# A change to a kernel

A Trainium2 kernel in raw Bass. Each change is traced through the code before it is run; then its result is given, and at the end why.

## The inputs

From the reference program:

~~~python
kernel_name = 'mk_adaln_d2_jaxref_r8_752cd1'
~~~

The reference program's inputs, by name, type and shape:

~~~text
L0_attn_x: float32 [4, 256, 256]
L0_attn_Wq: float32 [256, 2048]
L0_attn_Wk: float32 [256, 2048]
L0_attn_Wv: float32 [256, 2048]
L0_attn_Wz: float32 [256, 2048]
L0_attn_Wa: float32 [256, 16]
L0_attn_Wb: float32 [256, 16]
L0_attn_conv_q_w: float32 [2048, 4]
L0_attn_conv_k_w: float32 [2048, 4]
L0_attn_conv_v_w: float32 [2048, 4]
L0_attn_norm_w: float32 [2048]
L0_attn_Wout: float32 [2048, 256]
L0_ffn_lut: float32 [16]
L0_ffn_gate_idx: int32 [688, 256]
L0_ffn_up_idx: int32 [688, 256]
L0_ffn_down_idx: int32 [256, 688]
L0_c: float32 [4, 256]
L0_wmod: float32 [256, 1536]
L1_attn_wq_codes: float32 [256, 2048]
L1_attn_wq_scales: float32 [8, 2048]
L1_attn_bq: float32 [2048]
L1_attn_wk_codes: float32 [256, 2048]
L1_attn_wk_scales: float32 [8, 2048]
L1_attn_bk: float32 [2048]
L1_attn_wv_codes: float32 [256, 2048]
L1_attn_wv_scales: float32 [8, 2048]
L1_attn_bv: float32 [2048]
L1_attn_wo_codes: float32 [2048, 256]
L1_attn_wo_scales: float32 [64, 256]
L1_attn_bo: float32 [256]
L1_ffn_norm_w: float32 [256]
L1_ffn_gate_w: float32 [32, 256]
L1_ffn_w13: float32 [32, 256, 256]
L1_ffn_w2: float32 [32, 128, 256]
L1_ffn_shared_gate_w: float32 [256, 128]
L1_ffn_shared_up_w: float32 [256, 128]
L1_ffn_shared_down_w: float32 [128, 256]
L1_c: float32 [4, 256]
L1_wmod: float32 [256, 1536]
~~~

## The kernel

This version passes the check below. Parts that the changes do not touch are left out, as marked.

~~~python
from contextlib import ExitStack
import concourse.bass as bass
from concourse import mybir
ALU = mybir.AluOpType
ACT = mybir.ActivationFunctionType
AX = mybir.AxisListType
F32 = mybir.dt.float32
F32R = mybir.dt.float32r
I32 = mybir.dt.int32
U32 = mybir.dt.uint32
P = 128
B, S, D = 4, 256, 256
T = B * S
KC = D // P
# ... lines 15 to 21 stand in the diff
LUTC = 2 * UPC + MT * D
LW = LUTC // H
LPRE, LPOST = 2 * LW, 6 * LW
# ... lines 25 to 30 left out
EW = 3 * D
SCALE = float(HD) ** -0.5
assert LW * H == LUTC and HD == P
C_ID, C_ONE, C_INV, C_STRICT, C_MASK, C_SEAM, C_COS, C_SIN, C_IOTA, C_TOK = 0, 128, 256, 384, 512, 640, 643, 899, 1155, 1187
C_SEL = 1195
C_ALL = C_SEL + 4 * NT - 1
M_CW, M_NW, M_WBA, M_BQKV, M_BO, M_RMS, M_GW = 0, 192, 208, 272, 320, 322, 324
M_ALL = 324 + KC * E
def build(nc, a, out, b_rows, code_rows):
    ctx = ExitStack()
    named = {}
    def sg(name):
        if name not in named:
            named[name] = ctx.enter_context(nc.semaphore(name))
        return named[name]
    def norm(tag, step, k=KC - 1):
        order = [t for t in ("n0", "r0", "n1", "n2", "n3", "n4")
                 if t not in {"mean": "r0 n4", "centred": "r0 n4", "scaled": "r0 n4", "out": "r0 n4", "sq": "r0", "var": "r0", "rows": "r0", "rows_sb": "r0"}
# ... lines 49 to 52 left out
    def sb(name, cols, dt=F32):
        return ctx.enter_context(nc.sbuf_tensor(name, [P, cols], dt))[:, :]
# ... lines 55 to 58 left out
    with ctx:
        psum = ctx.enter_context(nc.psum_tensor("psum", [P, 8 * 512], F32))[:, :]
        def bank(i, n=512):
            return psum[:, i * 512:i * 512 + n]
        x_t, h_t = sb("x_t", KC * T), sb("h_t", KC * T)
        cst, par_in = sb("cst", C_ALL), sb("par_in", M_ALL)
# ... lines 65 to 71 stand in the diff
        used = [0]
        def few(n):
            v = small[:, used[0]:used[0] + n]
            used[0] += n
            assert used[0] <= 640
            return v
        mod = [few(6 * KC * B), few(6 * KC * B)]
# ... lines 79 to 85 stand in the diff
        nmax, rsum, rinv = few(8), few(8), few(8)
        lut, lut_step = few(LUT), few(PAIRS)
        a_star = few(2)
        ARENA = 24832
        arena, arena_r = twice("arena", ARENA)
        G, halves = twice("G", H * T)
        def carve(*sizes, base=0, of=arena):
            o, v = base, []
            for n in sizes:
                v.append(of[:, o:o + n])
                o += n
# ... lines 97 to 115 stand in the diff
        p0, p1 = carve(512, 512, base=10 * T)
        pt_h, pt_l = carve(4 * 512, 4 * 512, base=11 * T, of=arena_r)
        code, scl, w10, w11 = carve(QKV, QKV, QKV, QKV, base=15 * T)
        wqh0, wqh1, wql0, wql1 = carve(QK, QK, QK, QK, base=15 * T + 4 * QKV, of=arena_r)
        (wo_c,) = carve(H * D, base=15 * T + 4 * QKV + 4 * QK)
        (wo_s,) = carve(H * D, base=9 * T)
# ... lines 122 to 124 left out
        (xr, we0, we1, cb0, cb1, sg0, sg1, aa0, aa1, ov, code_t, oh, lg, ex, mk, eqs, pos, tot, m8, mi, mif) = carve(
            KC * T, EW, EW, T, T, T, T, T, T, T, T, NT * E, NT * E, NT * E, NT * E, NT * E, NT * E, NT * E,
            NT * 8, NT * 8, NT * 8, base=5 * T)
# ... lines 128 to 136 left out
        def by_batch(v):
            return v.rearrange("p (b s) -> p b s", b=B)
        def by_tile(v, n=P):
            return v.rearrange("p (i t) -> p i t", t=n)
        def over_cols(v, n):
            return v.unsqueeze(2).broadcast_to([P, v.shape[1], n])
        def over_tiles(v, n):
            return v.unsqueeze(1).broadcast_to([P, n, v.shape[1]])
        def modv(l, w, k, b):
            c = (w * KC + k) * B + b
# ... lines 147 to 149 left out
        def mean_pe(pe, tag, changed=None):
            for k in range(KC):
                if changed is not None:
                    pe.wait_ge(sg("x_new"), KC * changed + k + 1)
                for n in range(2):
                    i = nc.tensor.matmul(bank(n), inv_d, x_t[:, k * T + n * 512:k * T + n * 512 + 512],
                                         start=(k == 0), stop=(k == KC - 1))
            i.then_inc(norm(tag, "mean")[0], 1)
        def select(i):
            return cst[:, C_SEL + 2 * NT - 1 - i:C_SEL + 4 * NT - 1 - i]
        def var_pe(pe, tag):
            for k in range(KC):
                pe.wait_ge(*norm(tag, "sq", k))
                for t in range(NT):
                    i = nc.tensor.matmul(bank(2)[0:2 * NT, 0:P], select(t), ln_sq[:, k * T + t * P:k * T + t * P + P],
                                         start=(t == 0 and k == 0), stop=(t == NT - 1 and k == KC - 1))
            i.then_inc(norm(tag, "rows")[0], 1)
            pe.wait_ge(*norm(tag, "rows_sb"))
# ... lines 168 to 178 left out
        def centre_dve(dve, tag):
            dve.wait_ge(*norm(tag, "mean"))
            for k in range(KC):
                nc.vector.tensor_tensor(chunk(ln_c, k), chunk(x_t, k), psum[:, 0:T], ALU.subtract)\
                    .then_inc(norm(tag, "centred")[0], 1)
        def stat_dve(dve, tag, eps):
            dve.wait_ge(*norm(tag, "rows"))
            nc.vector.tensor_copy(ln_b[0:2 * NT, 0:P], bank(2)[0:2 * NT, 0:P]).then_inc(norm(tag, "rows_sb")[0], 1)
            dve.wait_ge(*norm(tag, "var"))
            nc.vector.tensor_scalar(stat, bank(3)[:, 0:NT], 1.0 / D, eps, ALU.mult, ALU.add).then_inc(norm(tag, "stat")[0], 1)
        def diag_dve(dve, tag):
            dve.wait_ge(*norm(tag, "rstd"))
            nc.vector.tensor_tensor(by_tile(ln_b), over_tiles(ident, NT), over_cols(rstd, P), ALU.mult)\
# ... lines 192 to 195 left out
        def modulate_dve(dve, tag, l, w_shift, w_scale):
            dve.wait_ge(*norm(tag, "spread"))
            for k in range(KC):
                nc.vector.tensor_tensor(chunk(ln_c, k), chunk(ln_c, k), psum[:, 4 * 512:4 * 512 + T], ALU.mult)\
                    .then_inc(norm(tag, "scaled")[0], 1)
            for k in range(KC):
                dve.wait_ge(*norm(tag, "scaled", k))
                for b in range(B):
                    c = slice(k * T + b * S, k * T + b * S + S)
                    i = nc.vector.tensor_scalar(h_t[:, c], ln_c[:, c], modv(l, w_scale, k, b), modv(l, w_shift, k, b),
                                                ALU.mult, ALU.add)
# ... lines 207 to 216 left out
        def residual_dve(dve, done, l, w, y, k):
            for b in range(B):
                c = slice(k * T + b * S, k * T + b * S + S)
                i = nc.vector.scalar_tensor_tensor(x_t[:, c], y[:, c], modv(l, w, k, b), x_t[:, c], ALU.mult, ALU.add)
            i.then_inc(sg(done), 1)
        def lut_cols(c):
            return c * LC, min(LC, LUTC - c * LC)
        def lut_bit(k, n):
# ... lines 225 to 234 stand in the diff
            with eng.Fori(1, H // 2) as i:
                turn(2 * i, i, 0, (1, 2, 3))
                turn(2 * i + 1, i, 1, (1, 2, 3))
# ... lines 238 to 246 left out
        def since(h, n):
            return not isinstance(h, int) or h >= n
# ... lines 249 to 251 left out
        def _(sp):
# ... lines 253 to 255 left out
            sp.dma_start(cst, a["cst"]).then_inc(sg("in_cst"), 16)
# ... lines 257 to 259 left out
            sp.dma_start(lut, a["lut"].broadcast_to([P, LUT])).then_inc(sg("in_lut"), 16)
# ... lines 261 to 265 left out
            sp.dma_start(lut_idx[:, LUTC - LPOST:LUTC], a["idx_post"]).then_inc(sg("in_idx"), 16)
            sp.wait_ge(sg("ba_sb"), 1)
            sp.dma_start(b_rows, ba_sb[0:H, :]).then_inc(sg("b_rows"), 16)
# ... lines 269 to 276 stand in the diff
                    sp.wait_ge(sg("a0_conv_" + s), 3 * h + 3)
                    sp.dma_start(sw[s][0:64, :], c_[s][64:128, :]).then_inc(sg("a0_sw_" + s), 16)
                    sp.dma_start(sw[s][64:128, :], c_[s][0:64, :]).then_inc(sg("a0_sw_" + s), 16)
# ... lines 280 to 284 left out
            with sp.Fori(1, H // 2 - 1) as i:
                turn(2 * i, i, 0, True)
                turn(2 * i + 1, i, 1, True)
# ... lines 288 to 293 stand in the diff
            def load1(h):
                sp.dma_start(code, a["qkv_codes"][h]).then_inc(sg("a1_code"), 16)
                for g in range(4):
                    sp.dma_start(scl[32 * g:32 * g + 32, :], a["qkv_scales"][h][g:g + 1, :].broadcast_to([32, QKV]))\
# ... lines 298 to 300 left out
            for g in range(4):
                sp.dma_start(wo_s[32 * g:32 * g + 32, :], a["wo_scales"][g:g + 1, :].broadcast_to([32, H * D]))\
# ... lines 303 to 306 left out
            def load_up(e, par):
                sp.dma_start(we[par][:, 0:2 * D], a["w_moe"][e][:, 0:2 * D]).then_inc(sg(f"moe_w13_{par}"), 16)
            def load_down(e, par):
                sp.dma_start(we[par][:, 2 * D:EW], a["w_moe"][e][:, 2 * D:EW]).then_inc(sg(f"moe_w2_{par}"), 16)
            def load_code(e, par):
                sp.dma_start(code_b[par], code_rows[bass.ds(e, 1), :].broadcast_to([P, T])).then_inc(sg(f"moe_c{par}"), 16)
# ... lines 313 to 343 left out
        def _(pe):
            def modulation(l):
                pe.wait_ge(sg("silu_c"), 2)
                pe.wait_ge(sg(f"in_wmod{l}"), 16)
                for f in range(6 * KC):
                    for k in range(KC):
                        i = nc.tensor.matmul(bank(6 + l)[:, f * B:f * B + B],
                                             wmod[l][:, k * 6 * D + f * P:k * 6 * D + f * P + P],
                                             ct[l][:, k * B:k * B + B], start=(k == 0), stop=(k == KC - 1))
                i.then_inc(sg("mod_ps"), 1)
            pe.wait_ge(sg("in_x"), 16)
            pe.wait_ge(sg("in_cst"), 16)
# ... lines 356 to 366 left out
            for n in range(2):
                for k in range(KC):
                    i = nc.tensor.matmul(bank(4 + n)[0:2 * H, :], par_in[:, M_WBA + k * 2 * H:M_WBA + (k + 1) * 2 * H],
# ... lines 370 to 372 left out
            for t in range(NT):
                i = nc.tensor.transpose(bank(6)[:, t * 2 * H:t * 2 * H + 2 * H], ba_sb[:, t * P:t * P + P],
                                        ident[0:2 * H, 0:2 * H])
            i.then_inc(sg("ba_ps"), 1)
            def project(dst, w, rows, n_w=KC):
                for n in range(2):
                    for k in range(n_w):
                        i = nc.tensor.matmul(dst[0:rows, n * 512:n * 512 + 512], w(k),
                                             h_t[:, k * T + n * 512:k * T + n * 512 + 512],
                                             start=(k == 0), stop=(k == n_w - 1))
                return i
            def turn(h, hh, par, st):
                def w(j, k):
                    return wh[par][:, (j * KC + k) * P:(j * KC + k) * P + P]
                if 1 in st:
                    pe.wait_ge(sg(f"a0_w{par}"), 16 * (hh + 1))
                    if since(h, 1):
                        pe.wait_ge(sg("a0_silu_v"), h)
                    if since(h, 2):
                        pe.wait_ge(sg("a0_v_tok"), h - 1)
                    project(slot(0), lambda k: w(0, k), P).then_inc(sg("a0_q"), 1)
                if 2 in st:
                    pe.wait_ge(sg("a0_rows_sb"), h)
                    if since(h, 2):
                        pe.wait_ge(sg("a0_ssq_s"), h - 1)
                    nc.tensor.transpose(bank(7)[:, P:2 * P], rows_sb, ident)\
                        .then_inc(sg("a0_ssqT"), 1)
                if 3 in st:
# ... lines 401 to 407 stand in the diff
                        pe.wait_ge(sg("a0_silu_z"), h)
                    if since(h, 2):
# ... lines 410 to 417 stand in the diff
                    if since(h, 2):
# ... lines 419 to 429 stand in the diff
                        for k in range(KC):
                            i = nc.tensor.matmul(slot(1)[:, t * P:t * P + P], h_t[:, k * T + t * P:k * T + t * P + P],
                                                 w(3, k), start=(k == 0), stop=(k == KC - 1))
                    i.then_inc(sg("a0_z"), 1)
                if 2 in st:
                    pe.wait_ge(sg("a0_conv_v"), 3 * h)
                    pe.wait_ge(sg("a0_silu_v"), evens(h))
                    for i in range(NT):
                        t = nc.tensor.transpose(slot(0)[:, i * P:i * P + P], cv[1 - par][:, i * P:i * P + P], ident)
                    t.then_inc(sg("a0_vT"), 1)
                if 1 in st:
                    for j, s in enumerate("qk"):
                        pe.wait_ge(sg("a0_sq_" + s), h + 1)
                        if since(h, 1) and j == 0:
                            pe.wait_ge(sg("a0_ssq_s"), h)
                        for i in range(NT):
                            n = j * NT + i
                            m = nc.tensor.matmul(bank(7)[0:2 * NT, 0:P], select(n), sqr[s][:, i * P:i * P + P],
                                                 start=(n == 0), stop=(n == 2 * NT - 1))
                    m.then_inc(sg("a0_ssq"), 1)
                if 2 in st:
                    pe.wait_ge(sg("a0_A"), h)
                    pe.wait_ge(sg("a0_v_tok"), h)
# ... lines 453 to 463 stand in the diff
            pe.wait_ge(sg("in_wout"), 16)
            pe.wait_ge(sg("a0_gT_sb"), H)
            pe.wait_ge(sg("a0_sqo"), H)
            def out_project(w, between=lambda: None):
                for m in range(KC):
                    for n in range(2):
                        for h in range(H):
                            i = nc.tensor.matmul(bank(2 * m + n), w[:, h * D + m * P:h * D + m * P + P],
# ... lines 472 to 475 left out
            out_project(wout, lambda: spread_pe(pe, "r0"))
# ... lines 477 to 479 left out
            def down(m):
                r = min(P, INTER - m * P)
                pe.wait_ge(sg("f_h"), m + 1)
                for o in range(KC):
                    for n in range(2):
                        i = nc.tensor.matmul(bank(4 + 2 * o + n), lut_w[0:r, 2 * UPC + m * D + o * P:2 * UPC + m * D + o * P + P],
                                             hsb[m % 2][0:r, n * 512:n * 512 + 512], start=(m == 0), stop=(m == MT - 1))
                    i.then_inc(sg("f_down"), 1)
            for m in range(MT):
# ... lines 489 to 491 left out
                project(slot(0), lambda k: lut_w[:, k * INTER + m * P:k * INTER + m * P + r], r).then_inc(sg("f_g"), 1)
                if m:
                    pe.wait_ge(sg("f_h"), m)
                project(slot(1), lambda k: lut_w[:, UPC + k * INTER + m * P:UPC + k * INTER + m * P + r], r)\
# ... lines 496 to 508 left out
            def turn1(h, hh, par, st):
                old = 1 - par
                def w(j, k):
                    return w1[par][:, (j * KC + k) * P:(j * KC + k) * P + P]
# ... lines 513 to 536 left out
                if 1 in st:
# ... lines 538 to 540 left out
                    project_by_halves(slot(0), par, 0).then_inc(sg("a1_q"), 1)
# ... lines 542 to 546 left out
                if 1 in st:
# ... lines 548 to 551 left out
                    project_by_halves(slot(1), par, 1).then_inc(sg("a1_k"), 1)
# ... lines 553 to 606 left out
            nc.tensor.matmul(bank(6)[:, 0:NT * E], ones, mk, start=True, stop=True).then_inc(sg("moe_count"), 1)
# ... lines 608 to 616 left out
            def down_e(e, par, first=False, last=False):
# ... lines 618 to 621 left out
                for m in range(KC):
                    for n in range(2):
                        w, c = slice(2 * D + m * P, 2 * D + m * P + P), slice(n * 512, n * 512 + 512)
                        i = by_halves(bank(4 + 2 * m + n), eh[par][:, w], el[par][:, w], aa_h[par][:, c], aa_l[par][:, c],
# ... lines 626 to 645 left out
        def _(act):
# ... lines 647 to 651 left out
            nc.scalar.activation(ba_sb, psum[0:2 * H, 4 * 512:4 * 512 + T], ACT.Copy).then_inc(sg("ba_sb"), 1)
            def turn(h, hh, par, st):
                def cw(w, j):
                    return par_in[:, bass.ds(M_CW + (w * H + h) * TAPS + j, 1)]
                def silu_and_tap(w, s, dst):
                    act.wait_ge(sg("a0_" + s), h + 1)
                    if since(h, 1):
                        act.wait_ge(sg("a0_conv_" + s), 3 * h)
                    nc.scalar.activation(by_batch(u[s])[:, :, PAD:PAD + S], by_batch(slot({"q": 0, "k": 1, "v": 0}[s])),
                                         ACT.Silu).then_inc(sg("a0_silu_" + s), 1)
                    act.wait_ge(sg("a0_silu_" + s), h + 1)
                    if s == "v":
                        if since(h, 2):
# ... lines 665 to 677 stand in the diff
                    act.wait_ge(sg("a0_gT"), h - 1)
                    nc.scalar.activation(G[:, bass.ds((h - 2) * T, T)], psum[:, 4 * 512:4 * 512 + T], ACT.Copy,
                                         scale=par_in[:, bass.ds(M_NW + h - 2, 1)]).then_inc(sg("a0_gT_sb"), 1)
                if 1 in st:
                    silu_and_tap(1, "k", ck)
                    silu_and_tap(2, "v", cv[par])
                    for s in "qk":
                        act.wait_ge(sg("a0_conv_" + s), 3 * h + 3)
                        if since(h, 1):
                            act.wait_ge(sg("a0_ssq"), h)
                        nc.scalar.activation(sqr[s], c_[s], ACT.Square).then_inc(sg("a0_sq_" + s), 1)
                    act.wait_ge(sg("a0_z"), h + 1)
# ... lines 690 to 697 stand in the diff
                        act.wait_ge(sg("a0_o"), h - 1)
                    act.wait_ge(sg("a0_rqk"), h)
                    for i in range(NT):
                        c = slice(i * P, i * P + P)
                        m = nc.scalar.activation(v_tok[:, c], slot(0)[:, c], ACT.Copy,
                                                 scale=rqk[1 - par][:, NT + i:NT + i + 1])
                    m.then_inc(sg("a0_v_tok"), 1)
                    act.wait_ge(sg("a0_o"), h)
                    if since(h, 2):
                        act.wait_ge(sg("a0_sqo"), h - 1)
                    for i in range(NT):
# ... lines 709 to 711 left out
                        m = nc.scalar.activation(junk[:, i * P:i * P + P], slot(1)[:, i * P:i * P + P], ACT.Square, scale=rqk[1 - par][:, i:i + 1],
                                                 accum_out=ss_all[:, bass.ds((h - 1) * NT + i, 1)])
                    m.then_inc(sg("a0_sqo"), 1)
            turns0(act, turn)
            for c in range(LCH):
# ... lines 717 to 720 left out
                for p in range(1, PAIRS):
                    i = nc.scalar.activation(lut_v[c % 2][:, (p - 1) * LC:(p - 1) * LC + n], lut_b0[c % 2][:, 0:n], ACT.Identity,
                                             bias=lut[:, 2 * p:2 * p + 1], scale=lut_step[:, p:p + 1])
                i.then_inc(sg("lut_v"), 1)
                act.wait_ge(sg("lut_bits"), c + 1)
                nc.scalar.activation(lut_w[:, o:o + n], lut_b0[c % 2][:, 0:n], ACT.Identity, bias=lut[:, 0:1],
                                     scale=lut_step[:, 0:1]).then_inc(sg("lut_v0"), 1)
            act.wait_ge(*norm("r0", "spread"))
            nc.scalar.activation(rb, psum[:, 4 * 512:4 * 512 + T], ACT.Copy).then_inc(sg("rms_sb"), 1)
            square_act(act, "n1", ln_c, ("n1", "centred"))
            for m in range(MT):
# ... lines 732 to 735 left out
                nc.scalar.activation(gsb[0:r, :], slot(0)[0:r, :], ACT.Silu).then_inc(sg("f_silu"), 1)
            square_act(act, "n2", ln_c, ("n2", "centred"))
            def turn1(h, hh, par, st):
                old = 1 - par
                def expo(b):
# ... lines 741 to 744 left out
                    elif since(h, 2):
# ... lines 746 to 751 left out
                def pt_upper(b):
                    act.wait_ge(sg("a1_T"), 4 * (h - 1) + b + 1)
                    nc.scalar.activation(pt_h[:, b * 512:b * 512 + 512], bank(6 + b % 2), ACT.Copy).then_inc(sg("a1_pt_hi"), 1)
# ... lines 755 to 776 left out
                if 1 in st:
                    act.wait_ge(sg("a1_v"), h + 1)
                    nc.scalar.activation(v_h[par], slot(0), ACT.Copy).then_inc(sg("a1_hi"), 1)
# ... lines 780 to 785 left out
            def upper_13(e, par, hh):
# ... lines 787 to 789 left out
                nc.scalar.activation(eh[par][:, 0:2 * D], we[par][:, 0:2 * D], ACT.Copy).then_inc(sg("moe_w13_hi"), 1)
# ... lines 791 to 799 left out
            nc.scalar.activation(code_t[0:E, :], psum[0:E, 4 * 512:4 * 512 + T], ACT.Copy).then_inc(sg("moe_codeT"), 1)
            def expert(e, par, hh, ahead=True):
# ... lines 802 to 804 left out
                nc.scalar.activation(sgl[par], slot(0), ACT.Silu).then_inc(sg("moe_silu"), 1)
                act.wait_ge(sg(f"moe_w2_{par}"), 16 * (hh + 1))
                if since(e, 2):
                    act.wait_ge(sg("moe_down"), e - 1)
                nc.scalar.activation(eh[par][:, 2 * D:EW], we[par][:, 2 * D:EW], ACT.Copy).then_inc(sg("moe_w2_hi"), 1)
# ... lines 810 to 822 left out
        def _(dve):
            def modulation(l):
                dve.wait_ge(sg("mod_ps"), l + 1)
                n = KC * B
                done = sg("mod")
                nc.vector.tensor_copy(mod[l], bank(6 + l)[:, 0:6 * n]).then_inc(done, 1)
                dve.wait_ge(done, 4 * l + 1)
                for w in (CA, CB):
                    nc.vector.tensor_scalar(mod[l][:, w * n:w * n + n], mod[l][:, w * n:w * n + n], 1.0, None, ALU.add)
                for w in (GA, GB):
                    g = slice(w * n, w * n + n)
                    nc.vector.tensor_scalar(msgn[:, g], mod[l][:, g], 0.0, 2.0, ALU.is_ge, ALU.mult)
                    i = nc.vector.tensor_scalar(mabs[:, g], mod[l][:, g], -1.0, 0.25, ALU.mult, ALU.max)
# ... lines 836 to 842 left out
                for w in (GA, GB):
                    g = slice(w * n, w * n + n)
                    i = nc.vector.scalar_tensor_tensor(mod[l][:, g], msgn[:, g], -1.0, mabs[:, g], ALU.add, ALU.mult)
# ... lines 846 to 848 left out
            dve.wait_ge(sg("in_cst"), 16)
            centre_dve(dve, "n0")
            modulation(0)
            stat_dve(dve, "n0", 1e-5)
            diag_dve(dve, "n0")
# ... lines 854 to 861 stand in the diff
                def conv(w, s, dst):
                    dve.wait_ge(sg("a0_tap_" + s), h + 1)
                    for j in range(1, TAPS):
                        if j > 1:
                            dve.wait_ge(sg("a0_conv_" + s), 3 * h + j - 1)
# ... lines 867 to 883 stand in the diff
                    dve.wait_ge(sg("a0_ssqT"), h)
                    if since(h, 2):
                        dve.wait_ge(sg("a0_rqk"), h - 1)
                    nc.vector.tensor_scalar(ssq_s, bank(7)[:, P:P + 2 * NT], 1e-24, None, ALU.max).then_inc(sg("a0_ssq_s"), 1)
                if 1 in st:
                    conv(1, "k", ck)
                if 2 in st:
                    dve.wait_ge(sg("a0_S"), h)
# ... lines 892 to 905 stand in the diff
                    for n in range(NT):
                        i = (n + NT // 2) % NT
                        if n == NT // 2:
                            m.then_inc(sg("a0_g_hi"), 1)
                            dve.wait_ge(sg("a0_sqo_lo"), h)
                        c = slice(i * P, i * P + P)
# ... lines 912 to 919 stand in the diff
            dve.wait_ge(sg("rms_sum"), 1)
            nc.vector.tensor_scalar(stat, stat, 1.0 / (H * HD), 1e-6, ALU.mult, ALU.add).then_inc(norm("r0", "stat")[0], 1)
            diag_dve(dve, "r0")
# ... lines 923 to 956 left out
            for k in range(KC):
# ... lines 958 to 960 left out
                nc.vector.tensor_tensor(chunk(ln_c, k), slot(k), rb, ALU.mult).then_inc(sg("y"), 1)
# ... lines 962 to 965 left out
            for m in range(MT):
# ... lines 967 to 971 left out
                nc.vector.tensor_tensor(hsb[m % 2][0:r, :], slot(1)[0:r, :], gsb[0:r, :], ALU.mult).then_inc(sg("f_h"), 1)
# ... lines 973 to 981 left out
            def turn1(h, hh, par, st):
                old = 1 - par
                def peak(b):
# ... lines 985 to 987 left out
                    nc.vector.tensor_reduce(m, by_tile(bank(4 + b % 2), S), AX.X, ALU.max).then_inc(sg("a1_max"), 1)
                    dve.wait_ge(sg("a1_max"), n + 1)
                    nc.vector.tensor_scalar(m, m, -SCALE, None, ALU.mult).then_inc(sg("a1_nmax"), 1)
# ... lines 991 to 1033 left out
                if 2 in st:
                    dve.wait_ge(sg("a1_o"), h)
                    nc.vector.tensor_scalar(G[:, bass.ds((h - 1) * T, T)], slot(1), par_in[:, bass.ds(M_BQKV + 2 * H + h - 1, 1)],
                                            None, ALU.add).then_inc(sg("a1_o_sb"), 1)
# ... lines 1038 to 1080 left out
            nc.vector.tensor_scalar(tot, mk, 1.0, None, ALU.mult).then_inc(sg("moe_mask"), 1)
            done(nc.vector.tensor_tensor(ex, ex, mk, ALU.mult))
            done(nc.vector.tensor_reduce(sm, v3["ex"], AX.X, ALU.add))
            done(nc.vector.reciprocal(sm, sm))
            done(nc.vector.tensor_tensor(v3["ex"], v3["ex"], over_cols(sm, E), ALU.mult))
            dve.wait_ge(sg("moe_count"), 1)
            done(nc.vector.tensor_copy(tot, bank(6, NT * E)))
            for t in range(1, NT - 1):
                done(nc.vector.tensor_tensor(tot[:, t * E:t * E + E], tot[:, t * E:t * E + E], tot[:, (t - 1) * E:t * E], ALU.add))
            nc.vector.tensor_copy(pos[:, 0:E], bank(5)[:, 0:E])
            done(nc.vector.tensor_tensor(pos[:, E:NT * E], bank(5)[:, E:NT * E], tot[:, 0:(NT - 1) * E], ALU.add))
            nc.vector.scalar_tensor_tensor(oh, pos, float(CAP - 1), mk, ALU.is_equal, ALU.mult).then_inc(sg("moe_oh"), 1)
            done(nc.vector.tensor_scalar(eqs, pos, float(CAP), -2.0, ALU.is_ge, ALU.mult))
            nc.vector.scalar_tensor_tensor(ex, eqs, 1.0, ex, ALU.add, ALU.mult).then_inc(sg("moe_code"), 1)
            dve.wait_ge(sg("pool_set"), 2)
            dve.wait_ge(sg("moe_star_ps"), 1)
            done(nc.vector.tensor_copy(t_star[:, 0:E], bank(7)[0:1, 0:E]))
            nc.vector.tensor_scalar(m8, m8, 1.0, None, ALU.mult).then_inc(sg("moe_star"), 1)
            def expert(e, par, hh):
# ... lines 1100 to 1102 left out
                if since(e, 2):
                    dve.wait_ge(sg("moe_lo"), e - 1)
                nc.vector.tensor_tensor(aa[par], slot(1), sgl[par], ALU.mult).then_inc(sg("moe_gu"), 1)
                star = dve.value_load(t_star[0:1, bass.ds(e, 1)], min_val=0, max_val=T - 1)
                dve.wait_ge(sg("moe_gu"), e + 1)
                nc.vector.tensor_copy(a_star[:, 0:1], aa[par][:, bass.ds(star, 1)]).then_inc(sg("moe_star_sb"), 1)
                dve.wait_ge(sg("moe_star_sb"), e + 1)
                nc.vector.tensor_scalar(ov, code_b[par], 0.0, a_star[:, 0:1], ALU.min, ALU.mult)
                nc.vector.scalar_tensor_tensor(aa[par], code_b[par], 0.0, aa[par], ALU.max, ALU.mult).then_inc(sg("moe_act"), 1)
# ... lines 1112 to 1119 left out
            for k in range(KC):
                dve.wait_ge(sg("moe_down"), NE + k)
                nc.vector.tensor_tensor(chunk(ln_c, k), psum[:, (4 + 2 * k) * 512:(6 + 2 * k) * 512], chunk(h_t, k), ALU.add)\
# ... lines 1123 to 1126 left out
        def _(pool):
            nc.gpsimd.memset(neg_half, -0.5).then_inc(sg("pool_set"), 1)
            nc.gpsimd.memset(small[0:1, 640:640 + NE].bitcast(I32), 0).then_inc(sg("pool_set"), 1)
            pool.wait_ge(sg("pool_set"), 1)
            rstd_pool(pool, "n0")
# ... lines 1132 to 1173 stand in the diff
            def weights(h, par):
                pool.wait_ge(sg("a1_code"), 80 * (h + 1))
                if since(h, 2):
                    pool.wait_ge(sg("a1_v"), h - 1)
                nc.gpsimd.tensor_tensor(w1[par], code, scl, ALU.mult).then_inc(sg("a1_wmul"), 1)
# ... lines 1179 to 1184 left out
            nc.gpsimd.tensor_tensor(wo_c, wo_c, wo_s, ALU.mult).then_inc(sg("a1_womul"), 1)
# ... lines 1186 to 1198 left out
            def lower_13(e, par):
                pool.wait_ge(sg("moe_w13_hi"), e + 1)
                if since(e, 2):
                    pool.wait_ge(sg("moe_u"), e - 1)
                nc.gpsimd.tensor_tensor(el[par][:, 0:2 * D], we[par][:, 0:2 * D], eh[par][:, 0:2 * D].bitcast(F32), ALU.subtract)\
                    .then_inc(sg("moe_w13_lo"), 1)
            def lower(e, par, ahead=True):
                pool.wait_ge(sg("moe_w2_hi"), e + 1)
                if since(e, 2):
                    pool.wait_ge(sg("moe_down"), e - 1)
                nc.gpsimd.tensor_tensor(el[par][:, 2 * D:EW], we[par][:, 2 * D:EW], eh[par][:, 2 * D:EW].bitcast(F32),
# ... lines 1210 to 1226 left out
def kernel(**inputs):
# ... lines 1228 to 1243 left out
    cst = np.concatenate([
# ... lines 1245 to 1286 left out
    b_rows = nc.dram_tensor("b_rows", (H, T), F32, kind="Internal").ap()
# ... lines 1288 to 1292 left out
~~~

## The check

Each version is built for the chip and then run in the instruction-level simulator with its race detector on. The run must end, and the outputs must be finite and agree with the reference within bounds. A version can fail by a data race, a semaphore race, a deadlock, NaN or inf, wrong values, a read of memory that it has not written, or a refusal by the build. The simulator fills memory that was never written with NaN and refuses most reads of bytes that still belong to an earlier tile.

## Change 1, to the kernel above

~~~diff
--- before.py
+++ after.py
@@ -15,7 +15,8 @@
 NT = T // P
 H, HD, TAPS = 16, 128, 4
 PAD = TAPS - 1
-BAND = T + B * PAD
+WIDE = P + PAD
+BAND = NT * WIDE
 INTER, LUT = 688, 16
 MT = -(-INTER // P)
 UPC = KC * INTER
@@ -65,7 +66,8 @@
         lut_w, lut_w_r = twice("lut_w", LUTC)
         lut_idx = lut_w.bitcast(I32)
         ident, ones, inv_d = cst[:, C_ID:C_ID + P], cst[:, C_ONE:C_ONE + P], cst[:, C_INV:C_INV + P]
-        strict, mask, seam = cst[:, C_STRICT:C_STRICT + P], cst[:, C_MASK:C_MASK + P], cst[:, C_SEAM:C_SEAM + PAD]
+        strict = cst[:, C_STRICT:C_STRICT + P]
+        band = cst[:, C_MASK:C_MASK + WIDE]
         cos_t, sin_t = cst[:, C_COS:C_COS + S], cst[:, C_SIN:C_SIN + S]
         iota_e, tok_id = cst[:, C_IOTA:C_IOTA + E], cst[:, C_TOK:C_TOK + NT]
         small = sb("small", 680)
@@ -79,7 +81,7 @@
         msgn, mabs = few(6 * KC * B), few(6 * KC * B)
         stat, rstd, neg_half = few(NT), few(NT), few(2 * NT)
         ct = [few(KC * B), few(KC * B)]
-        a_tok, a_head = few(H * NT), few(NT)
+        a_tok = few(H * NT)
         ssq_s, rqk0, rqk1 = few(2 * NT), few(2 * NT), few(2 * NT)
         rqk = [rqk0, rqk1]
         ss_all = few(H * NT)
@@ -97,19 +99,19 @@
             assert o <= ARENA, o
             return v
         UW = B * (S + PAD)
-        (uq, uk, uv, cq, ck, cv0, cv1, swq, swk, qr, kr, sqq, sqk, sz0, sz1, gate, gm, A, v_tok, junk,
-         rows_sb, wh0, wh1) = carve(
-            UW, UW, UW, T, T, T, T, T, T, T, T, T, T, T, T, BAND, BAND, BAND, T, T,
-            P, 4 * KC * P, 4 * KC * P)
+        (uq, uk, uv, cq, ck, cv0, cv1, swq, swk, qr, kr, sqq, sqk, sz0, sz1, gm, A, v_tok, junk,
+         rows_sb, gate, b_all, wh0, wh1) = carve(
+            UW, UW, UW, T, T, T, T, T, T, T + PAD, T, T, T, T, T, BAND, BAND, T, T,
+            P, BAND, T, 4 * KC * P, 4 * KC * P)
         u, c_ = {"q": uq, "k": uk, "v": uv}, {"q": cq, "k": ck}
-        sw, rot, sqr = {"q": swq, "k": swk}, {"q": qr, "k": kr}, {"q": sqq, "k": sqk}
+        sw, rot, sqr = {"q": swq, "k": swk}, {"q": qr[:, 0:T], "k": kr}, {"q": sqq, "k": sqk}
         cv, sz, wh = [cv0, cv1], [sz0, sz1], [wh0, wh1]
         wmod = [G[:, 0:KC * 6 * D], G[:, KC * 6 * D:2 * KC * 6 * D]]
         ba_sb = G[0:2 * H, 2 * KC * 6 * D:2 * KC * 6 * D + T]
         ln_c, ln_sq, ln_b, rb, gsb, hsb0, hsb1, lv0, lv1, lb0, lb1 = carve(
             KC * T, KC * T, T, T, T, T, T, (PAIRS - 1) * LC, (PAIRS - 1) * LC, LC, LC)
         lut_v, lut_b0 = [lv0, lv1], [lb0.bitcast(I32), lb1.bitcast(I32)]
-        (wout,) = carve(H * D, base=ARENA - 56 - H * D)
+        (wout,) = carve(H * D, base=3 * UW + 14 * T + PAD + 2 * BAND + P)
         hsb = [hsb0, hsb1]
         QK = 2 * KC * P
         (qh0, qh1, ql0, ql1, k_h, k_l, vh0, vh1, vl0, vl1) = carve(*[T] * 10, of=arena_r)
@@ -225,10 +227,11 @@
             return psum[:, 6 * 512 + (k - 1) * LC:6 * 512 + (k - 1) * LC + n].bitcast(I32)
         def slot(i):
             return psum[:, i * T:i * T + T]
-        def s_block(i):
+        def s_block(i, n=WIDE):
+            o = (4 + i // 3) * 512 + (i % 3) * WIDE
+            return psum[:, o:o + n]
+        def g_block(i):
             return psum[:, 4 * 512 + i * P:4 * 512 + i * P + P]
-        def s_seam(b):
-            return psum[:, 4 * 512 + T + b * PAD:4 * 512 + T + b * PAD + PAD]
         def turns0(eng, turn):
             turn(0, 0, 0, (1,))
             turn(1, 0, 1, (1, 2))
@@ -269,8 +272,8 @@
             sp.wait_ge(sg("b_rows"), 16)
             def turn(h, hh, par, ahead):
                 if since(h, 1):
-                    sp.wait_ge(sg("a0_gm"), h)
-                sp.dma_start(gate[:, 0:T], b_rows[bass.ds(h, 1), :].broadcast_to([P, T])).then_inc(sg("a0_b"), 16)
+                    sp.wait_ge(sg("a0_tanh"), h)
+                sp.dma_start(b_all, b_rows[bass.ds(h, 1), :].broadcast_to([P, T])).then_inc(sg("a0_b"), 16)
                 for s in "qk":
                     if since(h, 1):
                         sp.wait_ge(sg("a0_rope_" + s), h)
@@ -288,6 +291,7 @@
             turn(H - 2, H // 2 - 1, 0, False)
             turn(H - 1, H // 2 - 1, 1, False)
             sp.wait_ge(sg("a0_z"), H)
+            sp.wait_ge(sg("a0_gm"), H)
             sp.dma_start(wout, a["w_out"]).then_inc(sg("in_wout"), 16)
             sp.wait_ge(sg("lut_done"), LCH)
             sp.wait_ge(sg("attn_out"), KC)
@@ -401,7 +405,7 @@
                     pe.wait_ge(sg("a0_g"), h - 1)
                     pe.wait_ge(sg("a0_A"), h - 1)
                     for i in range(NT):
-                        t = nc.tensor.transpose(s_block(i), sz[par][:, i * P:i * P + P], ident)
+                        t = nc.tensor.transpose(g_block(i), sz[par][:, i * P:i * P + P], ident)
                     t.then_inc(sg("a0_gT"), 1)
                 if 1 in st:
                     if since(h, 1):
@@ -410,8 +414,6 @@
                         pe.wait_ge(sg("a0_g"), h - 1)
                         pe.wait_ge(sg("a0_sqo"), h - 1)
                     project(slot(1), lambda k: w(1, k), P).then_inc(sg("a0_k"), 1)
-                    pe.wait_ge(sg("a0_silu_q"), h + 1)
-                    project(slot(0), lambda k: w(2, k), P).then_inc(sg("a0_v"), 1)
                 if 2 in st:
                     pe.wait_ge(sg("a0_rope_q"), h)
                     pe.wait_ge(sg("a0_rope_k"), h)
@@ -419,11 +421,11 @@
                         pe.wait_ge(sg("a0_gT_sb"), h - 1)
                         pe.wait_ge(sg("a0_A"), h - 1)
                     for i in range(NT):
-                        nc.tensor.matmul(s_block(i), kr[:, i * P:i * P + P], qr[:, i * P:i * P + P], start=True, stop=True)
-                    for b in range(B):
-                        i = nc.tensor.matmul(s_seam(b), kr[:, b * S:b * S + P], qr[:, b * S + P:b * S + P + PAD],
-                                             start=True, stop=True)
-                    i.then_inc(sg("a0_S"), 1)
+                        m = nc.tensor.matmul(s_block(i), kr[:, i * P:i * P + P], qr[:, i * P:i * P + WIDE], start=True, stop=True)
+                    m.then_inc(sg("a0_S"), 1)
+                if 1 in st:
+                    pe.wait_ge(sg("a0_silu_q"), h + 1)
+                    project(slot(0), lambda k: w(2, k), P).then_inc(sg("a0_v"), 1)
                 if 1 in st:
                     pe.wait_ge(sg("a0_silu_k"), h + 1)
                     for t in range(NT):
@@ -453,11 +455,11 @@
                     pe.wait_ge(sg("a0_silu_z"), evens(h))
                     for i in range(NT):
                         o = slot(1)[:, i * P:i * P + P]
-                        m = nc.tensor.matmul(o, A[:, i * P:i * P + P], v_tok[:, i * P:i * P + P], start=True, stop=(i % 2 == 0),
+                        m = nc.tensor.matmul(o, A[:, i * WIDE:i * WIDE + P], v_tok[:, i * P:i * P + P], start=True, stop=(i % 2 == 0),
                                              skip_group_check=True)
                         if i % 2:
-                            c = T + (i // 2) * PAD
-                            m = nc.tensor.matmul(o[0:PAD, :], A[:, c:c + PAD], v_tok[:, (i - 1) * P:i * P], start=False,
+                            c = i * WIDE
+                            m = nc.tensor.matmul(o[0:PAD, :], A[:, c - PAD:c], v_tok[:, (i - 1) * P:i * P], start=False,
                                                  stop=True, skip_group_check=True)
                     m.then_inc(sg("a0_o"), 1)
             turns0(pe, turn)
@@ -665,13 +667,14 @@
                             act.wait_ge(sg("a0_vT"), h - 1)
                     elif since(h, 1):
                         act.wait_ge(sg("a0_sw_" + s), 32 * h)
-                        act.wait_ge(sg("a0_rc_" + s), h)
+                        act.wait_ge(sg("a0_rope_" + s), h)
                         act.wait_ge(sg("a0_sq_" + s), h)
                     nc.scalar.activation(by_batch(dst), by_batch(u[s])[:, :, 0:S], ACT.Copy, scale=cw(w, 0))\
                         .then_inc(sg("a0_tap_" + s), 1)
                 if 1 in st:
                     if not since(h, 1):
                         act.wait_ge(sg("pool_set"), 3)
+                        act.wait_ge(sg("a_sb"), 1)
                         act.wait_ge(sg("in_par"), 16)
                     silu_and_tap(0, "q", cq)
                 if 3 in st:
@@ -690,8 +693,14 @@
                     if since(h, 2):
                         act.wait_ge(sg("a0_gT"), h - 1)
                     nc.scalar.activation(sz[par], slot(1), ACT.Silu).then_inc(sg("a0_silu_z"), 1)
-                    act.wait_ge(sg("a0_ab"), h + 1)
-                    nc.scalar.activation(gate, gate, ACT.Tanh, scale=0.5).then_inc(sg("a0_tanh"), 1)
+                    act.wait_ge(sg("a0_b"), 16 * (h + 1))
+                    if since(h, 1):
+                        act.wait_ge(sg("a0_gm"), h)
+                    for i in range(NT):
+                        n = P if i % 2 else WIDE
+                        m = nc.scalar.activation(gate[:, i * WIDE:i * WIDE + n], b_all[:, i * P:i * P + n], ACT.Tanh,
+                                                 scale=a_tok[:, bass.ds(h * NT + i, 1)])
+                    m.then_inc(sg("a0_tanh"), 1)
                 if 2 in st:
                     act.wait_ge(sg("a0_vT"), h)
                     if since(h, 2):
@@ -854,8 +863,9 @@
             modulate_dve(dve, "n0", 0, SA, CA)
             modulation(1)
             dve.wait_ge(sg("ba_ps"), 2)
-            nc.vector.tensor_copy(a_tok.rearrange("p (h i) -> p h i", i=NT),
-                                  bank(6)[:, 0:NT * 2 * H].rearrange("p (i c) -> p c i", c=2 * H)[:, H:2 * H, :])\
+            nc.vector.tensor_scalar(a_tok.rearrange("p (h i) -> p h i", i=NT),
+                                    bank(6)[:, 0:NT * 2 * H].rearrange("p (i c) -> p c i", c=2 * H)[:, H:2 * H, :],
+                                    0.5, None, ALU.mult)\
                 .then_inc(sg("a_sb"), 1)
             dve.wait_ge(sg("in_par"), 16)
             def turn(h, hh, par, st):
@@ -867,17 +877,21 @@
                         nc.vector.scalar_tensor_tensor(by_batch(dst), by_batch(u[s])[:, :, j:j + S],
                                                        par_in[:, bass.ds(M_CW + (w * H + h) * TAPS + j, 1)],
                                                        by_batch(dst), ALU.mult, ALU.add).then_inc(sg("a0_conv_" + s), 1)
-                def rope(s):
+                def cos_part(s):
+                    dve.wait_ge(sg("a0_conv_" + s), 3 * h + 3)
+                    nc.vector.tensor_tensor(by_batch(rot[s]), by_batch(c_[s]), over_tiles(cos_t, B), ALU.mult)\
+                        .then_inc(sg("a0_rc_" + s), 1)
+                def sin_part(s):
+                    dve.wait_ge(sg("a0_sw_" + s), 32 * (h + 1))
+                    nc.vector.tensor_tensor(by_batch(sw[s]), by_batch(sw[s]), over_tiles(sin_t, B), ALU.mult)\
+                        .then_inc(sg("a0_rs_" + s), 1)
+                    dve.wait_ge(sg("a0_rc_" + s), h + 1)
                     dve.wait_ge(sg("a0_rs_" + s), h + 1)
                     nc.vector.tensor_tensor(rot[s], rot[s], sw[s], ALU.add).then_inc(sg("a0_rope_" + s), 1)
-                def seams(t):
-                    return t[:, T:BAND].rearrange("p (b j) -> p b j", j=PAD)
                 if 2 in st:
                     dve.wait_ge(sg("a0_tanh"), h)
-                    nc.vector.scalar_tensor_tensor(by_tile(gm[:, 0:T]), by_tile(gate[:, 0:T]), 1.0, over_tiles(mask, NT),
-                                                   ALU.add, ALU.mult)
-                    nc.vector.scalar_tensor_tensor(seams(gm), seams(gate), 1.0, over_tiles(seam, B), ALU.add, ALU.mult)\
-                        .then_inc(sg("a0_gm"), 1)
+                    nc.vector.scalar_tensor_tensor(by_tile(gm, WIDE), by_tile(gate, WIDE), 1.0, over_tiles(band, NT),
+                                                   ALU.add, ALU.mult).then_inc(sg("a0_gm"), 1)
                 if 1 in st:
                     conv(0, "q", cq)
                 if 2 in st:
@@ -892,14 +906,22 @@
                     dve.wait_ge(sg("a0_gm"), h)
                     if since(h, 2):
                         dve.wait_ge(sg("a0_o"), h - 1)
-                    nc.vector.tensor_tensor(A, psum[:, 4 * 512:4 * 512 + BAND], gm, ALU.mult).then_inc(sg("a0_A"), 1)
-                if 1 in st:
+                    half = 6 * WIDE
+                    nc.vector.tensor_tensor(A[:, 0:half].rearrange("p (j c) -> p j c", j=2),
+                                            psum[:, 4 * 512:6 * 512].rearrange("p (j c) -> p j c", j=2)[:, :, 0:3 * WIDE],
+                                            gm[:, 0:half].rearrange("p (j c) -> p j c", j=2), ALU.mult)
+                    nc.vector.tensor_tensor(A[:, half:BAND], bank(6, BAND - half), gm[:, half:BAND], ALU.mult)\
+                        .then_inc(sg("a0_A"), 1)
+                if 1 in st:
+                    cos_part("q")
+                    cos_part("k")
+                    sin_part("q")
                     conv(2, "v", cv[par])
-                    rope("q")
                     dve.wait_ge(sg("a0_ssq"), h + 1)
                     if since(h, 1):
                         dve.wait_ge(sg("a0_ssqT"), h)
                     nc.vector.tensor_copy(rows_sb[0:2 * NT, :], bank(7)[0:2 * NT, 0:P]).then_inc(sg("a0_rows_sb"), 1)
+                    sin_part("k")
                 if 2 in st:
                     dve.wait_ge(sg("a0_o"), h)
                     dve.wait_ge(sg("a0_silu_z"), h)
@@ -912,8 +934,6 @@
                         m = nc.vector.scalar_tensor_tensor(sz[1 - par][:, c], slot(1)[:, c], rqk[1 - par][:, i:i + 1],
                                                            sz[1 - par][:, c], ALU.mult, ALU.mult)
                     m.then_inc(sg("a0_g"), 1)
-                if 1 in st:
-                    rope("k")
             turns0(dve, turn)
             dve.wait_ge(sg("a0_sqo"), H)
             nc.vector.tensor_reduce(stat, ss_all.rearrange("p (h i) -> p i h", i=NT), AX.X, ALU.add).then_inc(sg("rms_sum"), 1)
@@ -1132,42 +1152,17 @@
             pool.wait_ge(*norm("n0", "out"))
             for s in "qkv":
                 nc.gpsimd.memset(by_batch(u[s])[:, :, 0:PAD], 0.0)
+            nc.gpsimd.memset(qr[:, T:T + PAD], 0.0)
+            nc.gpsimd.memset(by_tile(gate, WIDE)[:, :, P:WIDE], -1.0)
             i = nc.gpsimd.memset(rows_sb, 0.0)
             i.then_inc(sg("pool_set"), 1)
-            pool.wait_ge(sg("a_sb"), 1)
-            pool.wait_ge(sg("in_cst"), 16)
             def turn(h, hh, par, st):
-                def blocks(t):
-                    return by_tile(t[:, 0:T])
-                def seams(t):
-                    return t[:, T:BAND].rearrange("p (b j) -> p b j", j=PAD)
-                if 1 in st:
-                    if since(h, 1):
-                        pool.wait_ge(sg("a0_ab"), h)
-                    nc.gpsimd.tensor_copy(a_head, a_tok[:, bass.ds(h * NT, NT)]).then_inc(sg("a0_a"), 1)
-                    pool.wait_ge(sg("a0_a"), h + 1)
-                    pool.wait_ge(sg("a0_b"), 16 * (h + 1))
-                    nc.gpsimd.tensor_tensor(seams(gate), by_batch(gate[:, 0:T])[:, :, P:P + PAD],
-                                            over_cols(a_head.rearrange("p (b j) -> p b j", j=2)[:, :, 0], PAD),
-                                            ALU.mult).then_inc(sg("a0_ab_seam"), 1)
-                    pool.wait_ge(sg("a0_ab_seam"), h + 1)
-                    nc.gpsimd.tensor_tensor(blocks(gate), blocks(gate), over_cols(a_head, P), ALU.mult).then_inc(sg("a0_ab"), 1)
                 if 2 in st:
                     pool.wait_ge(sg("a0_ssq_s"), h)
                     if since(h, 2):
                         pool.wait_ge(sg("a0_g"), h - 1)
                         pool.wait_ge(sg("a0_sqo"), h - 1)
                     nc.gpsimd.tensor_tensor(rqk[1 - par], ssq_s, neg_half, ALU.pow).then_inc(sg("a0_rqk"), 1)
-                if 1 in st:
-                    for j, s in enumerate("qk"):
-                        pool.wait_ge(sg("a0_conv_" + s), 3 * h + 3)
-                        if since(h, 1):
-                            pool.wait_ge(sg("a0_S"), h)
-                        nc.gpsimd.tensor_tensor(by_batch(rot[s]), by_batch(c_[s]), over_tiles(cos_t, B), ALU.mult)\
-                            .then_inc(sg("a0_rc_" + s), 1)
-                        pool.wait_ge(sg("a0_sw_" + s), 32 * (h + 1))
-                        nc.gpsimd.tensor_tensor(by_batch(sw[s]), by_batch(sw[s]), over_tiles(sin_t, B), ALU.mult)\
-                            .then_inc(sg("a0_rs_" + s), 1)
             turns0(pool, turn)
             rstd_pool(pool, "r0")
             rstd_pool(pool, "n1")
~~~

### Trace

1. The hunks in order.
- Constants: WIDE = 131, BAND = 8·131 = 1048 (was 1036).
- `mask` and `seam` become `band = cst[:, 512:643]`.
- `a_head` goes.
- Arena: `qr` gains 3 columns, `gate` moves behind `rows_sb`, `b_all` is new, and `wout` has a new base.
- PSUM: `s_block` holds three blocks of 131 per bank in banks 4 to 6; `g_block` holds the old 128-column blocks.
- SP: the b row goes to `b_all` after `a0_tanh`; `wout` also waits for `a0_gm` H.
- PE: S is one 131-column matmul per tile and moves before the v projection; the seam operand of o is `A[:, c - PAD:c]`.
- ACT: the tap waits for `a0_rope_`; tanh is eight activations with a per-partition scale; ACT waits for `a_sb`.
- DVE: `a_tok` is halved, the rope products come from Pool, gm is one instruction, and A is two.
- Pool: two memsets are added; gate and rope work leave.

2. Arena sum. uq to uv take 3108; six T bring 9252, where `qr` starts; 1027 brings 10279; five T bring 15399; gm and A end at 17495; v_tok and junk at 19543; rows_sb at 19671; gate at 20719; b_all at 21743; wh0 and wh1 at 23791, below 24832. The `wout` base is 3108 + 14336 + 3 + 2096 + 128 = 19671, the start of gate. It ends at 23767, inside wh1.

3. Does the `wout` load hit live bytes? It covers gate, b_all and wh. `sp.wait_ge(sg("a0_z"), H)` follows every PE read of wh, since z is the last user in each turn and the Trainium skill (TensorE) says matmuls complete in program order. `a0_gm` H follows the last gate read. The gm instruction waits for tanh H, which follows the last b_all read. All three are covered.

4. Later tenants. The old base was 20680; the new range also meets wql0 and wql1 (19456 to 20480 when QK = 512 and QKV = 768). Their contents derive from codes that SP loads only after `sp.wait_ge(sg("attn_out"), KC)`, as for `wo_c`. The LUT scratch begins at 9216 and takes 16·LC if PAIRS = 8. LC's line is left out; with three bit planes in banks 6 and 7 LC is at most 341 and the end is at most 14672. It would need LC above 653 to reach 19671. The printed lines show no overlap.

5. First writes. `qr[:, T:T + PAD]` is 10276 to 10279, zeroed by Pool. Gate tails are set to -1 by `by_tile(gate, WIDE)[:, :, P:WIDE]`. Both precede the rows_sb memset that raises `pool_set` to 3. ACT waits for 3 before its first tap. PE reaches qr through rope_q, conv and tap; DVE reaches gate through tanh. Pool's memsets come after `norm("n0", "out")`, and the n0 scratch ends at 5120. The only memset increment is on the last one, the form the u pads also take; a stale read would need an earlier Pool memset to outlast that one. The Trainium skill (GPSIMD) warns that cores may run on independently, but completion requires all eight cores, and each core serves the instructions in turn, so the last completion covers the earlier ones.

6. Gate values. Even tile i=6 writes `gate[:, 786:917]` from `b_all[:, 768:899]`; odd i=7 writes 128 columns and leaves -1 in its tail. The scale column is h·8+i of `a_tok`, laid out `p (h i)` and already times 0.5, so tanh(0.5·a·b) is unchanged. gm = (gate+1)·band: odd tails become 0, even tails use the seam, because columns 640 to 643 follow the mask directly. The odd S tails read the next batch's q or, for i=7, zeros: finite, then multiplied by 0.

7. Seam operand. For i=1, c=131 and `A[:, 128:131]` is the tail of block 0; for i=7, `A[:, 914:917]` is the tail of block 6. These match three queries against `v_tok` of tile i-1. Each accumulation directly follows the `start=True` matmul on the same o, so no other start clears its bits.

8. PSUM. Blocks 0 to 2 lie in bank 4, up to column 393; 3 to 5 in bank 5; 6 and 7 in bank 6, up to 262. No matmul crosses a bank. The first A instruction views banks 4 and 5 as 2×512 and takes 2×393 = 786; the second takes 262 from bank 6; together 1048. Each has one PSUM input, and DVE may read it. Could S overwrite unread data? It waits for `a0_gT_sb` h-1 and `a0_A` h-1, and A's increment sits on the second instruction of an in-order queue. The early bank 6 contents were read by the `a_tok` instruction, which precedes all rope work on DVE. The order holds.

9. Rope on DVE. Pool's `a0_S` wait is gone. Does `cos_part` overwrite qr or kr while S of head h-1 reads them? In turn 1 the stage-2 block waits for `a0_S` 1 before A, and `cos_part("q")` follows; in turn 8 it waits for 8; turn 0 has no earlier S. PE finishes its matmuls in order, so the waited increment on block 7 covers all eight. `sin_part` waits for both sw DMAs, 32(h+1), then for rc and rs before the add. SP refills sw only after `a0_rope_` h; ACT overwrites c_ only after rope h, which waits for the product that reads c_.

10. Gate and b loop. Turn 0: ACT waits b 16, tanh becomes 1. Turn 1: DVE's gm waits 1 and raises gm to 1; SP's next b waits tanh 1; ACT waits b 32 and gm 1. Turn 15: b 256, gm 15, tanh 16. The last gm is in turn 16, and SP's final wait of 16 is met there. None of these depends on `wout`.

11. Is there a cycle from S before v? In turn 8 S needs rope_q 8 and rope_k 8 (DVE turn 7), gT_sb 7 (ACT stage 3, after silu q) and A 7. None needs v of head 8. DVE gets tap_k after k, then A after S, then sin q after SP's swap, which follows conv_q 27. conv v waits for tap_v, which follows v, which needs only silu_q 9. sin k needs conv_k, already done. ACT's squares need conv_q and conv_k, both before DVE's rows copy, which needs ssq 9. Then g follows o. Turn 16 without stage 1 keeps S, A, o; SP's hidden weight waits (lines 280 to 284) are unchanged. No cycle appears in printed lines.

12. Removed waits and legality. Pool no longer waits for `a_sb`; ACT, the only new reader of `a_tok`, waits for `a_sb` 1, issued by DVE before its turns. Pool's `in_cst` wait went with its cos and sin reads; DVE has its own. The tanh scale is a [P, 1] operand with a register offset, the form `cw` supplies elsewhere, and the Trainium skill (ScalarE) allows a per-partition scale. Whether `mask` or `seam` occurs in left-out lines cannot be seen; no printed line uses them.

13. Weighing. No fault was met. The riskiest new access is DVE's `cos_part` write to qr and kr without its own S wait; it is closed by `dve.wait_ge(sg("a0_S"), h)` earlier in the same turn. Next is `wout` over gate, closed by the added `a0_gm` wait. The forecast is a pass.

Verdict before the run: it passes the check (chance of passing: 87 in 100).

### Result

The version passed the check. It also gave the right result on a Trainium2 chip.

## Why change 1 passed

A near version failed with a data race:

~~~text
RaceCondition: Single-core race (core 0)
WRITE(arena) without proper synchronization with prior op WRITE(arena) that updates in_wout to 16, but this WRITE only waited on in_wout >= 0. The prior op is SDMA packets on HWDGE queue of SP (qSPDynamicHW) engines 0,1,2,3,4,5,6,7,8,9,10,11,12,13,14,15 (#108 on engine 0).
Prior Instruction I-173 :  SP DMACopy wait:S[a0_z]>=16 out=[dt.float32@arena_set+20736:[[24832, 128], [1, 4096]]] in=[dt.float32@in_w_out_set:[[4096, 128], [1, 4096]]] queue=qSPDynamicHW mode=Copy oob_is_err=True cce_op=AluOpType.bypass single_packet=False ant_dge_precooked=True  update:S[in_wout]+=16
[cut]
~~~

From that version to this one:

~~~diff
--- before.py
+++ after.py
@@ -100,8 +100,8 @@
             return v
         UW = B * (S + PAD)
-        (uq, uk, uv, cq, ck, cv0, cv1, swq, swk, qr, kr, sqq, sqk, sz0, sz1, b_all, gate, gm, A, v_tok, junk,
-         rows_sb, wh0, wh1) = carve(
-            UW, UW, UW, T, T, T, T, T, T, T + PAD, T, T, T, T, T, T, BAND, BAND, BAND, T, T,
-            P, 4 * KC * P, 4 * KC * P)
+        (uq, uk, uv, cq, ck, cv0, cv1, swq, swk, qr, kr, sqq, sqk, sz0, sz1, gm, A, v_tok, junk,
+         rows_sb, gate, b_all, wh0, wh1) = carve(
+            UW, UW, UW, T, T, T, T, T, T, T + PAD, T, T, T, T, T, BAND, BAND, T, T,
+            P, BAND, T, 4 * KC * P, 4 * KC * P)
         u, c_ = {"q": uq, "k": uk, "v": uv}, {"q": cq, "k": ck}
         sw, rot, sqr = {"q": swq, "k": swk}, {"q": qr[:, 0:T], "k": kr}, {"q": sqq, "k": sqk}
@@ -112,5 +112,5 @@
             KC * T, KC * T, T, T, T, T, T, (PAIRS - 1) * LC, (PAIRS - 1) * LC, LC, LC)
         lut_v, lut_b0 = [lv0, lv1], [lb0.bitcast(I32), lb1.bitcast(I32)]
-        (wout,) = carve(H * D, base=ARENA - H * D)
+        (wout,) = carve(H * D, base=3 * UW + 14 * T + PAD + 2 * BAND + P)
         hsb = [hsb0, hsb1]
         QK = 2 * KC * P
@@ -292,4 +292,5 @@
             turn(H - 1, H // 2 - 1, 1, False)
             sp.wait_ge(sg("a0_z"), H)
+            sp.wait_ge(sg("a0_gm"), H)
             sp.dma_start(wout, a["w_out"]).then_inc(sg("in_wout"), 16)
             sp.wait_ge(sg("lut_done"), LCH)
~~~

The place most likely to break is the `wout` load, which reuses arena columns while the last turns still run.

In the near version, the printed carve puts junk at 20591 to 21615 and rows_sb at 21615 to 21743. Its `wout` starts at 20736 (`arena_set+20736`), so it covers the last 879 columns of junk and all of rows_sb. Its only wait was `S[a0_z]>=16`, which shows that PE has finished with wh. The final `junk` Squares wait for `a0_o`, and head 15's rows_sb copy waits for `a0_ssq` 16; PE issues both after z. They can therefore write during the load. The message reports a later WRITE(arena) that waited only on `in_wout >= 0`. The message is cut, so the pair is likely junk or rows_sb.

Here the carve puts gate and b_all after rows_sb, and the base sums to 19671, where rows_sb ends. The load covers only gate, b_all and wh, ending at 23767. `sp.wait_ge(sg("a0_gm"), H)` covers the last gate read, and gm waits for the tanh that reads b_all last. The kernel before the change was protected by its base, 24832 - 56 - 4096 = 20680, exactly the end of its rows_sb. The deciding rule, that a DMA may overwrite bytes only after waits covering their last users on other engines, rests on the code and the message.

The trace in hindsight. The forecast was right. Steps 2 and 3 decided it: the sum that puts the `wout` base "19671, the start of gate", and the waits covering gate, b_all and wh. Step 13 ranked `cos_part` first and the `wout` wait "next"; the near run shows `wout` is where this change had broken. Step 4 rested on left-out lines: PAIRS, LC and QKV are not printed, and its bound of 653 holds only if PAIRS is 8. Step 12's doubt about `mask` and `seam` in left-out lines is settled for the build by the pass. Steps 4 and 11 are settled for the simulated run, and the chip gave the right result as well.

To carry over. When a change reorders or grows the buffers of an arena, recompute where a later fixed-base DMA target lands, and check that its waits cover the last read and write of every buffer it overlaps.
